# A change to a kernel

A Trainium2 kernel in raw Bass. Each change is traced through the code before it is run; then its result is given, and at the end why.

## The inputs

From the reference program:

~~~python
kernel_name = 'mk_adaln_d2_jaxref_r8_4572e6'
~~~

The reference program's inputs, by name, type and shape:

~~~text
L0_attn_x: float32 [2, 1024, 128]
L0_attn_W_r: float32 [128, 128]
L0_attn_b_r: float32 [128]
L0_attn_W_k: float32 [128, 128]
L0_attn_b_k: float32 [128]
L0_attn_W_v: float32 [128, 128]
L0_attn_b_v: float32 [128]
L0_attn_W_td: float32 [128, 128]
L0_attn_b_td: float32 [128]
L0_attn_global_decay: float32 [128]
L0_ffn_wqkv: float32 [2, 128, 1536]
L0_ffn_q_scale: float32 [2, 64]
L0_ffn_k_scale: float32 [2, 64]
L0_ffn_wo: float32 [2, 512, 128]
L0_ffn_ln_g: float32 [2, 128]
L0_ffn_ln_b: float32 [2, 128]
L0_ffn_w1: float32 [2, 128, 682]
L0_ffn_b1: float32 [2, 682]
L0_ffn_w2: float32 [2, 341, 128]
L0_ffn_b2: float32 [2, 128]
L0_c: float32 [2, 128]
L0_wmod: float32 [128, 768]
L1_attn_nu_log: float32 [64]
L1_attn_theta_log: float32 [64]
L1_attn_gamma_log: float32 [64]
L1_attn_B_re: float32 [64, 128]
L1_attn_B_im: float32 [64, 128]
L1_attn_C_re: float32 [128, 64]
L1_attn_C_im: float32 [128, 64]
L1_attn_D: float32 [128, 128]
L1_ffn_router_w: float32 [8, 128]
L1_ffn_router_bias: float32 [8]
L1_ffn_sw1: float32 [128, 256]
L1_ffn_sw3: float32 [128, 256]
L1_ffn_sw2: float32 [256, 128]
L1_ffn_ew1: float32 [8, 128, 128]
L1_ffn_ew2: float32 [8, 128, 128]
L1_c: float32 [2, 128]
L1_wmod: float32 [128, 768]
~~~

## The kernel

This version passes the check below. Parts that the changes do not touch are left out, as marked.

~~~python
from contextlib import ExitStack
import numpy as np
import concourse.bass as bass
from concourse import mybir
F32 = mybir.dt.float32
BF16 = mybir.dt.bfloat16
I32 = mybir.dt.int32
ALU = mybir.AluOpType
ACT = mybir.ActivationFunctionType
AX = mybir.AxisListType
P = 128
B, T = 2, 1024
NTOK = B * T
NT = NTOK // P
GW = 512
NG = NTOK // GW
GPB = NG // B
TPG = GW // P
LAYERS = 2
H, DH = 8, 64
W = 64
INNER = H * DH
HID = 341
HCH = [(0, 128), (128, 128), (256, 85)]
NE = 8
SEQ = 16
NCH = T // SEQ
PASSES = 4
EPS = 1e-5
TWO_PI = 6.283185
V_BR, V_BK, V_BV, V_BTD, V_GD = range(5)
V_LNG, V_LNB, V_B2 = 5, 7, 9
V_B1 = 11
V_C = 23
V_NU, V_TH, V_GAM, V_SGN = 27, 28, 29, 30
NV = 31
SA, CA, GA, SB, CB, GB = range(6)
class Steps:
    def __init__(self, eng, sem):
        self.eng, self.sem, self.base, self.n = eng, sem, 0, 0
    def did(self, ins):
        ins.then_inc(self.sem, 1)
        self.n += 1
    def sync(self):
        self.eng.wait_ge(self.sem, self.base + self.n)
    def one(self, ins):
        self.did(ins)
        self.sync()
    def enter(self, i, per):
        self.start, self.per = self.base + self.n, per
        self.base, self.n = self.start + i * per, 0
    def leave(self, times):
        assert self.n == self.per, (self.n, self.per)
        self.base, self.n = self.start + times * self.per, 0
def program(nc, a, out):
    with ExitStack() as ctx:
        def sb(name, shape, dt=F32):
            return ctx.enter_context(nc.sbuf_tensor(name, shape, dt))
        def ps(name, shape):
            return ctx.enter_context(nc.psum_tensor(name, shape, F32))
        def sem(name):
            return ctx.enter_context(nc.semaphore(name))
# ... lines 63 to 78 left out
        before = sb("before", [P, NE, NE])
# ... lines 80 to 129 left out
        hg = sb("hg", [P, 3, GW])
        vst = sb("vst", [P, B, NCH])
        cend = sb("cend", [P, B, NCH])
        cnt = sb("cnt", [P, 32])
# ... lines 134 to 156 left out
        def gsl(g):
            return slice(g * GW, (g + 1) * GW)
        def bof(g):
            return g // GPB
        def ln_no(stage, g):
            return stage * NG + g
        def stat_bank(n):
            if n >= 4 * NG:
                bank = psS[:, 1, :] if late_order[n - 4 * NG][0] else psT0[:, :]
            else:
                bank = psS[:, 0, :] if n // NG == 1 and n % 2 else psT0[:, :]
            return bank.rearrange("p (n d) -> p n d", n=TPG)
        def stat_flat(n):
            return stat_bank(n).rearrange("p n d -> p (n d)")
        def w2_bank(l, g):
            return psT0[:, :] if g == NG - 1 and l + 1 < LAYERS else psQK[:, 1, :]
        def out_bank(n):
            return psO[:, 1, :] if n >= 4 * NG and late_order[n - 4 * NG][0] else psT1[:, :]
# ... lines 175 to 177 left out
        def late_ln(kind, g):
            return 4 * NG + late_order.index((kind, g))
        def bank_before(n):
            if n < 4 * NG + 2:
                return n
            kind = late_order[n - 4 * NG][0]
            return max([4 * NG + k + 1 for k in range(n - 4 * NG) if late_order[k][0] == kind], default=4 * NG)
        def passed(l, i):
            return l * (NT - 1) + i + 1
        def tile(i):
            return slice(i * P, (i + 1) * P) if isinstance(i, int) else bass.ds(i * P, P)
        def some(count):
            return not (isinstance(count, int) and count <= 0)
        UNR = 3
# ... lines 192 to 241 left out
            def ln_norm(n, src=None):
                act.wait_ge(s["ln_rstd"], n + 1)
                if n >= 2:
                    act.wait_ge(s["ln_t2"], n - 1)
                src = stat_bank(n) if src is None else src
                for k in range(TPG):
                    act.activation(lnx[:, n % 2, k, :], src[:, k, :], ACT.Identity, bias=nmr[:, n % 2, k:k + 1],
                                   scale=rst[:, n % 2, k:k + 1]).then_inc(s["ln_norm"], 1)
            def ln_out(n, dst, scale, bias):
                act.wait_ge(s["ln_t2"], n + 1)
                act.activation(dst, out_bank(n), ACT.Identity, bias=bias, scale=scale).then_inc(s["ln_out"], 1)
            def mixer_norm(g):
                ln_norm(ln_no(0, g), xt[:, g * TPG:(g + 1) * TPG, :])
            def mixer_out(g):
                act.wait_ge(s["xT_fill"], g + 1)
                act.activation(x_cm[:, gsl(g)], psT0[:, :], ACT.Copy).then_inc(s["xT_evac"], 1)
                if g == 0:
                    act.wait_ge(s["mod_sc"], 1)
                b = bof(g)
                ln_out(ln_no(0, g), hsA[:, gsl(g)], mod[:, 0, CA, b:b + 1], mod[:, 0, SA, b:b + 1])
# ... lines 262 to 278 left out
            def stack_out(g):
                b = bof(g)
                ln_out(ln_no(1, g), z[:, gsl(g)], mod[:, 0, CB, b:b + 1], mod[:, 0, SB, b:b + 1])
# ... lines 282 to 286 left out
            def squares(n, part):
                act.wait_ge(s["qk_mm"], 2 * n + part + 1)
                if some(n):
                    act.wait_ge(s["ssq_done"], 2 * n - 1 + part)
                act.activation(sq[:, part * INNER:(part + 1) * INNER], psQK[:, part, :], ACT.Square).then_inc(s["sq_done"], 1)
            def four(bank):
                return bank[:, :].rearrange("p (c t) -> p c t", c=4)
            def v_copy(l, i, u):
                n = l * NT + i
                act.wait_ge(s["v_fill"], n + 1)
                src = psT1[:, :].rearrange("p (h d) -> p h d", h=H)
                if some(i - 1):
                    act.wait_ge(s["va_up"], passed(l, i - 2))
                act.activation(vB[:, u, :, 0:DH], src, ACT.Copy).then_inc(s["v_evac"], 1)
            def v_low(n, u):
                act.wait_ge(s["v_evac"], n + 1)
                act.activation(vA[0:64, u, :, 0:DH], vB[0:64, u, :, 0:DH], ACT.Copy).then_inc(s["va_low"], 1)
            def qk_copy(n, u):
                act.wait_ge(s["qT_fill"], n + 1)
                qd = qTp[:, :, :].rearrange("p (c e) t -> p c e t", e=2)
                for e in range(2):
                    r = slice(64 * e, 64 * e + 64)
                    act.activation(qd[r, :, e, :], four(psT0)[r], ACT.Copy).then_inc(s["qT_evac"], 1)
                act.wait_ge(s["kT_fill"], n + 1)
                act.activation(kT2[:, :, u::2, :], psT1[:, :].rearrange("p (c w t) -> p c w t", c=4, w=2),
                               ACT.Copy).then_inc(s["kT_evac"], 1)
            def exps(n, hb):
                act.wait_ge(s["negmax"], 2 * n + hb + 1)
                for h in range(4 * hb, 4 * hb + 4):
                    act.activation(prob[:, h, :], psS[:, hb, (h % 4) * P:(h % 4 + 1) * P], ACT.Exp,
                                   bias=nmx[:, h:h + 1]).then_inc(s["p_ready"], 1)
# ... lines 318 to 334 left out
            def mlp_ln_out(l, g):
                ln_out(ln_no(2 + l, g), hn[:, g % 2, :], vec[:, V_LNG + l:V_LNG + l + 1], vec[:, V_LNB + l:V_LNB + l + 1])
            def mlp_gelus(l, g):
                for j, (o, m) in enumerate(HCH):
                    if j == 1 and g + 1 < NG:
                        ln_norm(ln_no(2 + l, g + 1))
                    k = (l * NG + g) * 3 + j
                    act.wait_ge(s["g_mm"], k + 1)
                    if k >= 2:
                        act.wait_ge(s["hg_done"], k - 1)
                    c = V_B1 + 6 * l + 3 + j
                    act.activation(gel[0:m, k % 2, :], psS[0:m, k % 2, :], ACT.Gelu, bias=vec[0:m, c:c + 1]).then_inc(s["gelu_done"], 1)
# ... lines 347 to 378 left out
            def lru_out(g):
                b = bof(g)
                ln_out(late_ln(0, g), hn[:, g % 2, :], mod[:, 1, CA, b:b + 1], mod[:, 1, SA, b:b + 1])
            def expert_out(g):
                b = bof(g)
                ln_out(late_ln(1, g), hsA[:, gsl(g)], mod[:, 1, CB, b:b + 1], mod[:, 1, SB, b:b + 1])
# ... lines 385 to 414 left out
        def _(pool):
# ... lines 416 to 421 left out
            def copy(dst, src):
                return pool.tensor_scalar(dst, src, 1.0, 0.0, ALU.mult, ALU.add)
            def alone(k):
                pool.tensor_tensor(zeros2[:, k:k + 1], zeros[:, 0:1], zeros[:, 1:2], ALU.add)
            def ln_rstd(n):
                pool.wait_ge(s["ln_var"], n + 1)
                if n >= 2:
                    pool.wait_ge(s["ln_norm"], TPG * (n - 1))
                own.one(pool.tensor_tensor(rst[:, n % 2, :], mv[:, n % 2, :, 1], half[:, 0:TPG], ALU.pow))
                pool.tensor_tensor(nmr[:, n % 2, :], nmean[:, n % 2, :], rst[:, n % 2, :], ALU.mult).then_inc(s["ln_rstd"], 1)
# ... lines 432 to 447 left out
            for dst, src in ((4, V_NU), (5, V_TH), (6, V_GAM)):
                own.did(pool.tensor_tensor(sc[:, dst:dst + 1], fr[:, 0:1], vec[:, src:src + 1], ALU.pow))
            own.did(pool.tensor_tensor(sc[:, 0:1], fr[:, 0:1], vec[:, V_BTD:V_BTD + 1], ALU.pow))
            own.did(pool.tensor_tensor(sc[:, 2:3], fr[:, 0:1], vec[:, V_GD:V_GD + 1], ALU.pow))
            own.one(pool.tensor_scalar(fr[:, 1:2], vec[:, V_BTD:V_BTD + 1], 0.0, -T / 2, ALU.max, ALU.mult))
            own.one(pool.tensor_tensor(sc[:, 1:2], fr[:, 0:1], fr[:, 1:2], ALU.pow))
            own.did(pool.tensor_scalar(sc[:, 3:4], sc[:, 1:2], 1e-6, 0.0, ALU.mult, ALU.add))
            own.one(pool.tensor_scalar(fr[:, 2:3], sc[:, 4:5], -1.0, 0.0, ALU.mult, ALU.add))
            own.one(pool.tensor_tensor(sc[:, 7:8], fr[:, 0:1], fr[:, 2:3], ALU.pow))
            ln_rstd(ln_no(0, 0))
            ln_rstd(ln_no(0, 1))
            pool.wait_ge(s["mod_fin"], 1)
            copy(fr[:, 3:4], sc[:, 7:8]).then_inc(s["mod_sc"], 1)
            for g in range(2, NG):
                ln_rstd(ln_no(0, g))
            def current(g):
                c = gsl(g)
                pool.wait_ge(s["rcp_ready"], g + 1)
                own.one(pool.tensor_tensor(ekv[:, c], ekv[:, c], gek[:, c], ALU.mult))
                pool.wait_ge(s["r_ready"], g + 1)
                pool.tensor_tensor(ekv[:, c], ekv[:, c], rsg[:, c], ALU.mult).then_inc(s["cur_ready"], 1)
            for g in range(NG):
                pool.wait_ge(s["gek_ready"], g + 1)
                pool.wait_ge(s["sb_ready"], g + 1)
                pool.tensor_tensor(gek[:, gsl(g)], gek[:, gsl(g)], sbb[:, gsl(g)], ALU.add).then_inc(s["den_ready"], 1)
                if g:
                    current(g - 1)
            current(NG - 1)
            pool.wait_ge(s["ld_wa"], 64)
            rope_tables(0)
            pool.wait_ge(s["ld_lru"], 32)
            C1 = 1.0 / (2 * np.pi)
            CH = float(np.round(C1 * 4096 * 4) / (4096 * 4))
            CL = C1 - CH
            MAGIC = 1.5 * 2 ** 23
            th = sc[:, 5:6]
            def ts(dst, src, s1, s2, o0, o1):
                own.one(pool.tensor_scalar(dst, src, s1, s2, o0, o1))
            def tt(dst, x0, x1, op):
                own.one(pool.tensor_tensor(dst, x0, x1, op))
            c = lambda i: fr[:, i:i + 1]
            ts(sc[:, 8:9], vec[:, V_SGN:V_SGN + 1], TWO_PI, 0.0, ALU.mult, ALU.add)
            ts(c(4), th, 4097.0, 0.0, ALU.mult, ALU.add)
            tt(c(5), c(4), th, ALU.subtract)
            tt(c(4), c(4), c(5), ALU.subtract)
            tt(c(5), th, c(4), ALU.subtract)
            ts(c(6), c(4), CH, 0.0, ALU.mult, ALU.add)
            ts(c(7), c(4), CL, 0.0, ALU.mult, ALU.add)
            ts(c(8), c(5), C1, 0.0, ALU.mult, ALU.add)
            tt(c(7), c(7), c(8), ALU.add)
            ts(c(8), c(6), 4096.0, MAGIC, ALU.mult, ALU.add)
            ts(c(8), c(8), -MAGIC, 1.0 / 4096, ALU.add, ALU.mult)
            tt(c(6), c(6), c(8), ALU.subtract)
            tt(c(9), c(6), c(7), ALU.add)
            ts(tcos[:, :], tvec, c(8), 0.0, ALU.mult, ALU.add)
            ts(tsin[:, :], tcos[:, :], MAGIC, -MAGIC, ALU.add, ALU.add)
            tt(tcos[:, :], tcos[:, :], tsin[:, :], ALU.subtract)
            ts(tsin[:, :], tvec, c(9), 0.0, ALU.mult, ALU.add)
            tt(tsin[:, :], tcos[:, :], tsin[:, :], ALU.add)
            ts(tcos[:, :], tsin[:, :], MAGIC, -MAGIC, ALU.add, ALU.add)
            tt(tsin[:, :], tsin[:, :], tcos[:, :], ALU.subtract)
            ts(tcos[:, :], tsin[:, :], 1.0, 0.25, ALU.mult, ALU.add)
            ts(tvec, tcos[:, :], MAGIC, -MAGIC, ALU.add, ALU.add)
            pool.tensor_tensor(tcos[:, :], tcos[:, :], tvec, ALU.subtract).then_inc(s["tabs_phase"], 1)
            ts(c(10), sc[:, 6:7], vec[:, V_SGN:V_SGN + 1], 1.0, ALU.mult, ALU.mult)
            ts(c(11), c(10), -1.0, 0.0, ALU.mult, ALU.add)
            ts(wcs[:, 0, :], wlru[:, 2, :], c(10), 0.0, ALU.mult, ALU.add)
            ts(wcs[:, 1, :], wlru[:, 3, :], c(11), 0.0, ALU.mult, ALU.add)
            for g in range(NG):
                ln_rstd(ln_no(1, g))
                if g == 1:
                    pool.wait_ge(s["x_mixed"], NG)
                    pool.memset(vAB[:, :, :, :].rearrange("p k u (h d) -> p (k u h) d", h=H)[:, :, DH:], 1.0).then_inc(s["init"], 1)
                    pool.wait_ge(s["init"], 5)
            def stage(l, i, u):
                n = l * NT + i
                if some(i - 1):
                    pool.wait_ge(s["v_fill"], n - 1)
                alone(u)
                pool.tensor_tensor(hst[:, u, :], hsA[:, tile(i)], zeros[:, :], ALU.add).then_inc(s["staged"], 1)
            def heads(x, part):
                return x[:, part * INNER:(part + 1) * INNER].rearrange("p (h d) -> p h d", h=H)
            def rope_sum(n, part):
                r = slice(part * INNER, (part + 1) * INNER)
                pool.wait_ge(s["rope_ab"], 4 * n + 2 * part + 2)
                pool.tensor_tensor(ra[:, r], ra[:, r], rb[:, r], ALU.add).then_inc(s["rope_c"], 1)
            def k_normed(n):
                pool.wait_ge(s["rope_c"], 2 * n + 2)
                pool.wait_ge(s["rn_ready"], n + 1)
                if some(n):
                    pool.wait_ge(s["kT_fill"], n)
                pool.tensor_tensor(heads(qkn, 1), heads(ra, 1), nw[:, 0, 8:16].unsqueeze(2).to_broadcast([P, H, DH]),
                                   ALU.mult).then_inc(s["k_ready"], 1)
            def pool_body(l, i, u, left=2):
                n = l * NT + i
                if left > 1:
                    stage(l, i + 2, u)
                if left:
                    rope_sum(n + 1, 0)
                    pool.wait_ge(s["rope_c"], 2 * n + 3)
                    pool.wait_ge(s["v_evac"], n + 1)
                    if some(n):
                        pool.wait_ge(s["pv_done"], n)
                    pool.tensor_tensor(vA[64:128, 1 - u, :, 0:DH], vB[64:128, u, :, 0:DH],
                                       zeros[64:128, 0:1].unsqueeze(2).to_broadcast([64, H, DH]), ALU.add).then_inc(s["va_up"], 1)
                    pool.wait_ge(s["va_up"], passed(l, i))
                    rope_sum(n + 1, 1)
                    k_normed(n + 1)
            for l in range(LAYERS):
                n = l * NT
                pool.wait_ge(s["hsA_ready"], 2 * NG * l + 2)
                stage(l, 0, 0)
                stage(l, 1, 1)
                for part in range(2):
                    rope_sum(n, part)
                k_normed(n)
                pool.wait_ge(s["hsA_ready"], 2 * NG * (l + 1))
                pool_body(l, 0, 0)
                pool_body(l, 1, 1)
                with pool.Fori(1, NT // 2 - 1) as r:
                    pool_body(l, 2 * r, 0)
                    pool_body(l, 2 * r + 1, 1)
                pool_body(l, NT - 2, 0, 1)
                if l + 1 < LAYERS:
                    pool.wait_ge(s["rope_ab"], 4 * NT * (l + 1))
                    rope_tables(l + 1)
                for g in range(NG):
                    ln_rstd(ln_no(2 + l, g))
            ln_rstd(late_ln(0, 0))
            ln_rstd(late_ln(0, 1))
            for g in range(NG):
                t = slice((g % GPB) * GW, (g % GPB + 1) * GW)
                pool.wait_ge(s["bu_half"], 2 * g + 2)
                pool.tensor_tensor(ra[:, 0:GW], ra[:, 0:GW], rb[:, 0:GW], ALU.add).then_inc(s["lru_a"], 1)
                pool.wait_ge(s["lru_g"], g + 1)
                if g:
                    pool.wait_ge(s["y_done"], g)
                pool.tensor_tensor(hg[:, 1, :], z[:, gsl(g)], tsin[:, t], ALU.mult).then_inc(s["lru_m2"], 1)
                if g:
                    ln_rstd(late_ln(1, g - 1))
                if g + 2 < NG:
                    ln_rstd(late_ln(0, g + 2))
            ln_rstd(late_ln(1, NG - 1))
            pool.wait_ge(s["pairs_ready"], 2)
            own.one(pool.tensor_tensor(big4, big4, before[:, :, :].unsqueeze(1).to_broadcast(sh4), ALU.mult))
            pool.tensor_tensor(big4, big4, big5, ALU.add).then_inc(s["better_ready"], 1)
        @block.vector
        def _(dve):
            own = Steps(dve, s["dve"])
            def ln_stats(n, src):
                if n >= 2:
                    dve.wait_ge(s["ln_norm"], TPG * (n - 1))
                for k in range(TPG):
                    own.did(dve.bn_stats(st6[:, k, :], src[:, k, :]))
                own.sync()
                for k in range(TPG):
                    own.did(dve.bn_aggr(mv[:, n % 2, k, :], st6[:, k, :]))
                own.sync()
                own.did(dve.tensor_scalar(nmean[:, n % 2, :], mv[:, n % 2, :, 0], -1.0, None, ALU.mult))
                dve.tensor_scalar(mv[:, n % 2, :, 1], mv[:, n % 2, :, 1], EPS, None, ALU.add).then_inc(s["ln_var"], 1)
            own.one(dve.memset(ph[:, :, :], 0.0))
            own.one(dve.memset(cnt[:, :], 0.0))
            dve.wait_ge(s["ld_c"], 64)
            dve.wait_ge(s["ld_x"], 16 * NG)
            ln_stats(ln_no(0, 0), xt[:, 0:TPG, :])
            ln_stats(ln_no(0, 1), xt[:, TPG:2 * TPG, :])
            dve.wait_ge(s["mod_mm"], 1)
            own.one(dve.tensor_copy(mod[:, :, :, :], psQK[:, 0, 0:24].rearrange("p (b k n) -> p b k n", b=2, k=6)))
            for k in (CA, CB):
                own.did(dve.tensor_scalar(mod[:, :, k, :], mod[:, :, k, :], 1.0, None, ALU.add))
            for k in (GA, GB):
                gk = mod[:, :, k, :]
                own.one(dve.tensor_scalar(modt[:, 0, :, 0:2], gk, 0.0, 2.0, ALU.is_ge, ALU.mult))
                own.did(dve.tensor_scalar(modt[:, 0, :, 2:4], modt[:, 0, :, 0:2], -1.0, None, ALU.add))
                own.one(dve.scalar_tensor_tensor(out=modt[:, 1, :, 0:2], in0=gk, scalar=-1.0, in1=gk, op0=ALU.mult, op1=ALU.max))
                own.one(dve.scalar_tensor_tensor(out=gk, in0=modt[:, 1, :, 0:2], scalar=0.25, in1=modt[:, 0, :, 2:4],
                                                 op0=ALU.max, op1=ALU.mult))
            own.sync()
            dve.tensor_copy(modt[:, 0, 0, 0:1], mod[:, 0, 0, 0:1]).then_inc(s["mod_fin"], 1)
            def ln(n):
                dve.wait_ge(s["ln_t1"], n - NG + 1)
                ln_stats(n, stat_bank(n))
            for g in range(2, NG):
                ln_stats(ln_no(0, g), xt[:, g * TPG:(g + 1) * TPG, :])
            for g in range(NG):
                c = gsl(g)
                dve.wait_ge(s["kv_mm"], 2 * g + 2)
                dve.wait_ge(s["ek_ready"], g + 1)
                dve.scalar_tensor_tensor(out=ekv[:, c], in0=psO[:, g % 2, :], scalar=vec[:, V_BV:V_BV + 1],
                                         in1=ek[:, c], op0=ALU.add, op1=ALU.mult).then_inc(s["ekv_ready"], 1)
                dve.wait_ge(s["ekv_ready"], g + 1)
                td = sc[:, 0:1].to_broadcast([P, GW])
                last = g * GW - 1
                first = g % GPB == 0
                dve.tensor_tensor_scan(sbb[:, c], td, ek[:, c], 0.0 if first else sbb[:, last:last + 1],
                                       ALU.mult, ALU.add).then_inc(s["sb_ready"], 1)
                own.did(dve.tensor_tensor_scan(sab[:, c], td, ekv[:, c], 0.0 if first else sab[:, last:last + 1],
                                               ALU.mult, ALU.add))
                own.sync()
                own.one(dve.scalar_tensor_tensor(out=ekv[:, c], in0=ekv[:, c], scalar=sc[:, 2:3], in1=sab[:, c],
                                                 op0=ALU.mult, op1=ALU.add))
                dve.wait_ge(s["den_ready"], g + 1)
                dve.reciprocal(gek[:, c], gek[:, c]).then_inc(s["rcp_ready"], 1)
            cur = ekv.rearrange("p (b c j) -> p b c j", b=B, c=NCH)
            def at(j):
                return ph[:, :, j:j + SEQ * (NCH - 1) + 1:SEQ]
            both = [own, Steps(dve, s["dve_b"])]
            def membrane_pass(steps):
                for j in range(SEQ):
                    for b in range(B):
                        steps[b].sync()
                        steps[b].did(dve.scalar_tensor_tensor(out=vst[:, b, :], in0=at(j)[:, b, :], scalar=-0.3,
                                                              in1=cur[:, b, :, j], op0=ALU.mult, op1=ALU.add))
                    for b in range(B):
                        steps[b].sync()
                        steps[b].did(dve.scalar_tensor_tensor(out=at(j + 1)[:, b, :], in0=at(j)[:, b, :], scalar=-1.0,
                                                              in1=vst[:, b, :], op0=ALU.is_lt, op1=ALU.subtract))
            dve.wait_ge(s["cur_ready"], NG)
            with dve.Fori(0, PASSES - 1) as k:
                for st in both:
                    st.enter(k, 2 * SEQ)
                membrane_pass(both)
            for st in both:
                st.leave(PASSES - 1)
                st.sync()
            own.one(dve.tensor_copy(cend[:, :, :], at(0)))
            membrane_pass(both)
            for st in both:
                st.sync()
            own.one(dve.tensor_tensor(cend[:, :, :], cend[:, :, :], at(0), ALU.not_equal))
            own.one(dve.tensor_reduce(cnt[:, 0:1], cend[:, :, :], AX.XY, ALU.add))
            own.one(dve.transpose(cntT[:, :], cnt[:, :]))
            for q in range(4):
                own.did(dve.tensor_reduce(cntf[0:1, q:q + 1], cntT[32 * q:32 * q + 1, :], AX.X, ALU.add))
            own.sync()
            own.one(dve.tensor_reduce(cntf[0:1, 4:5], cntf[0:1, 0:4], AX.X, ALU.add))
            own.one(dve.tensor_copy(cnti[0:1, 0:1], cntf[0:1, 4:5]))
            changed = dve.value_load(cnti[0:1, 0:1], min_val=0, max_val=P * B * NCH)
            with dve.If(changed != 0):
                again = [Steps(dve, s["fallback"]), Steps(dve, s["fallback_b"])]
                with dve.Fori(0, NCH) as k:
                    for st in again:
                        st.enter(k, 2 * SEQ)
                    membrane_pass(again)
                for st in again:
                    st.leave(NCH)
                    st.sync()
            for g in range(NG):
                b, o = bof(g), (g % GPB) * GW
                own.one(dve.tensor_scalar(ekv[:, gsl(g)], ph[:, b, 1 + o:1 + o + GW], -1.0, mod[:, 0, GA, b:b + 1],
                                          ALU.is_lt, ALU.mult))
                dve.wait_ge(s["xT_evac"], g + 1)
                dve.tensor_tensor(x_cm[:, gsl(g)], x_cm[:, gsl(g)], ekv[:, gsl(g)], ALU.add).then_inc(s["x_mixed"], 1)
            dve.wait_ge(s["x_mixed"], NG)
            def shifted(dst, src, g, name):
                o = g * GW
                dve.tensor_copy(dst[0:64, o:o + GW], src[0:64, o:o + GW]).then_inc(s[name], 1)
                w = GW - (g % GPB == GPB - 1)
                dve.tensor_copy(dst[64:128, o + 1:o + 1 + w], src[64:128, o:o + w]).then_inc(s[name], 1)
            own.did(dve.memset(hsA[64:128, T:T + 1], 0.0))
            own.did(dve.memset(hsA[64:128, 0:1], 0.0))
            own.did(dve.memset(hsM[64:128, T:T + 1], 0.0))
            own.did(dve.memset(hsM[64:128, 0:1], 0.0))
            own.sync()
            ln(ln_no(1, 0))
            ln(ln_no(1, 1))
            for g in range(NG):
                if g + 2 < NG:
                    ln(ln_no(1, g + 2))
                dve.wait_ge(s["ln_out"], ln_no(1, g) + 1)
                shifted(hsA, z, g, "hsA_ready")
            def heads(x):
                return x.rearrange("p (h d) -> p h d", h=H)
            def rope_product(n, slot, part, c):
                r = slice(part * INNER, (part + 1) * INNER)
                dve.wait_ge(s["sq_done"], 2 * n + part + 1)
                if some(n):
                    dve.wait_ge(s[("q_ready", "k_ready")[part]], n)
                if c == 0:
                    i = dve.tensor_tensor(heads(ra[:, r]), heads(psQK[:, part, :]),
                                          rope[:, slot, 2 * part, :].unsqueeze(1).to_broadcast([P, H, DH]), ALU.mult)
                else:
                    i = dve.tensor_tensor(rb[:, r].rearrange("p (h a d) -> p h a d", h=H, a=2),
                                          psQK[:, part, :].rearrange("p (h a d) -> p h a d", h=H, a=2)[:, :, ::-1, :],
                                          rope[:, slot, 2 * part + 1, :].rearrange("p (a d) -> p a d", a=2).unsqueeze(1)
                                          .to_broadcast([P, H, 2, DH // 2]), ALU.mult)
                i.then_inc(s["rope_ab"], 1)
            y, y2 = nw[:, 2, :], nw[:, 1, :]
            def norm_first(n, slot):
                for part in range(2):
                    dve.wait_ge(s["sq_done"], 2 * n + part + 1)
                    dve.tensor_reduce(nw[:, 1, 8 * part:8 * part + 8], heads(sq[:, part * INNER:(part + 1) * INNER]),
                                      AX.X, ALU.add).then_inc(s["ssq_done"], 1)
                dve.wait_ge(s["ssq_done"], 2 * n + 2)
                own.did(dve.tensor_scalar(y2, y2, 1e-24, None, ALU.max))
                rope_product(n, slot, 0, 0)
                own.sync()
                own.did(dve.tensor_scalar(nwi[:, :], y2.bitcast(I32), 1, None, ALU.logical_shift_right))
                own.did(dve.tensor_scalar(nw[:, 3, :], y2, -0.5, None, ALU.mult))
                rope_product(n, slot, 0, 1)
                own.sync()
                own.did(dve.tensor_scalar(y.bitcast(I32), nwi[:, :], -1.0, float(0x5F3759DF), ALU.mult, ALU.add))
            def newton(n, k):
                own.sync()
                if k % 3 == 0:
                    own.did(dve.tensor_tensor(y2, y, y, ALU.mult))
                elif k % 3 == 1:
                    own.did(dve.tensor_tensor(y2, y2, nw[:, 3, :], ALU.mult))
                elif k < 3 * UNR - 1:
                    own.did(dve.scalar_tensor_tensor(out=y, in0=y2, scalar=1.5, in1=y, op0=ALU.add, op1=ALU.mult))
                else:
                    if some(n):
                        dve.wait_ge(s["k_ready"], n)
                    dve.scalar_tensor_tensor(out=nw[:, 0, :], in0=y2, scalar=1.5, in1=y, op0=ALU.add,
                                             op1=ALU.mult).then_inc(s["rn_ready"], 1)
            def norm_rest(n, slot, between):
                newton(n, 0)
                rope_product(n, slot, 1, 0)
                newton(n, 1)
                if between:
                    between()
                newton(n, 2)
                rope_product(n, slot, 1, 1)
                for k in range(3, 3 * UNR):
                    newton(n, k)
                dve.wait_ge(s["rn_ready"], n + 1)
                dve.wait_ge(s["rope_c"], 2 * n + 1)
                if some(n):
                    dve.wait_ge(s["qT_fill"], n)
                dve.tensor_tensor(heads(qkn[:, 0:INNER]), heads(ra[:, 0:INNER]),
                                  nw[:, 0, 0:8].unsqueeze(2).to_broadcast([P, H, DH]), ALU.mult).then_inc(s["q_ready"], 1)
            NORM_STEPS = 4 + 3 * UNR - 1
            def mid(l, g):
                n = l * NG + g
                dve.wait_ge(s["wo_done"], n + 1)
                dve.tensor_tensor(z[:, gsl(g)], z[:, gsl(g)], psQK[:, 0, :], ALU.add).then_inc(s["zmid"], 1)
                dve.wait_ge(s["zmid"], n + 1)
                shifted(hsM, z, g, "hsM_ready")
            def attn_body(l, i, left=2):
                n = l * NT + i
                def negmax(hb):
                    dve.wait_ge(s["s_done"], 2 * n + hb + 1)
                    dve.tensor_reduce(nmx[:, 4 * hb:4 * hb + 4], psS[:, hb, :].rearrange("p (h k) -> p h k", h=4),
                                      AX.X, ALU.max, negate=True).then_inc(s["negmax"], 1)
                negmax(0)
                if left:
                    norm_rest(n + 1, i + 1, lambda: negmax(1))
                else:
                    negmax(1)
                    mid(l, 0)
                if left > 1:
                    norm_first(n + 2, i + 2)
                ov = psO[:, :, 0:4 * (DH + 1)].rearrange("p b (h d) -> p b h d", h=4)
                dve.wait_ge(s["pv_done"], n + 1)
                own.one(dve.reciprocal(orc[:, :].rearrange("p (b h) -> p b h", b=2), ov[:, :, :, DH]))
                if some(n):
                    dve.wait_ge(s["oT_fill"], n)
                dve.tensor_tensor(osb[:, :].rearrange("p (b h d) -> p b h d", b=2, h=4), ov[:, :, :, 0:DH],
                                  orc[:, :].rearrange("p (b h) -> p b h", b=2).unsqueeze(3).to_broadcast([P, 2, 4, DH]),
                                  ALU.mult).then_inc(s["o_norm"], 1)
            for l in range(LAYERS):
                if l == 0:
                    dve.wait_ge(s["rope_ready"], 8)
                    norm_first(0, 0)
                norm_rest(l * NT, 0, None)
                norm_first(l * NT + 1, 1)
                attn_body(l, 0)
                attn_body(l, 1)
                with dve.Fori(1, NT // 2 - 1) as r:
                    own.enter(r - 1, 2 * (NORM_STEPS + 1))
                    attn_body(l, 2 * r)
                    attn_body(l, 2 * r + 1)
                own.leave(NT // 2 - 2)
                attn_body(l, NT - 2, 1)
                attn_body(l, NT - 1, 0)
                def gated(g, j):
                    o, m = HCH[j]
                    n = l * NG + g
                    k = n * 3 + j
                    dve.wait_ge(s["gelu_done"], k + 1)
                    dve.wait_ge(s["a_mm"], k + 1)
                    if n:
                        dve.wait_ge(s["w2_done"], n)
                    c = V_B1 + 6 * l + j
                    dve.scalar_tensor_tensor(out=hg[0:m, j, :], in0=psO[0:m, k % 2, :], scalar=vec[0:m, c:c + 1],
                                             in1=gel[0:m, k % 2, :], op0=ALU.add, op1=ALU.mult).then_inc(s["hg_done"], 1)
                ln(ln_no(2 + l, 0))
                mid(l, 1)
                for g in range(NG):
                    n = l * NG + g
                    if g + 1 < NG:
                        ln(ln_no(2 + l, g + 1))
                    gated(g, 0)
                    gated(g, 1)
                    gated(g, 2)
                    if g + 2 < NG:
                        mid(l, g + 2)
                    if g == NG - 1:
                        if l + 1 < LAYERS:
                            dve.wait_ge(s["rope_ready"], 8 * (l + 2))
                            norm_first((l + 1) * NT, 0)
                        else:
                            ln(late_ln(0, 0))
                    dve.wait_ge(s["w2_done"], n + 1)
                    dve.scalar_tensor_tensor(out=z[:, gsl(g)], in0=w2_bank(l, g), scalar=vec[:, V_B2 + l:V_B2 + l + 1],
                                             in1=z[:, gsl(g)], op0=ALU.add, op1=ALU.add).then_inc(s["z_ready"], 1)
                    dve.wait_ge(s["z_ready"], n + 1)
                    if l + 1 < LAYERS:
                        shifted(hsA, z, g, "hsA_ready")
                    else:
                        b = bof(g)
                        dve.scalar_tensor_tensor(out=x_cm[:, gsl(g)], in0=z[:, gsl(g)], scalar=mod[:, 0, GB, b:b + 1],
                                                 in1=x_cm[:, gsl(g)], op0=ALU.mult, op1=ALU.add).then_inc(s["x_mixed"], 1)
            dve.wait_ge(s["x_mixed"], 2 * NG)
            ln(late_ln(0, 1))
            for g in range(NG):
                b = bof(g)
                t = slice((g % GPB) * GW, (g % GPB + 1) * GW)
                dve.wait_ge(s["bu_mm"], 2 * g + 1)
                if g == 0:
                    dve.wait_ge(s["tabs_ready"], 2)
                else:
                    dve.wait_ge(s["lru_g"], g)
                dve.tensor_tensor(ra[:, 0:GW], psS[:, 0, :], tcos[:, t], ALU.mult).then_inc(s["bu_half"], 1)
                dve.wait_ge(s["bu_mm"], 2 * g + 2)
                dve.tensor_tensor(rb[:, 0:GW], psO[:, 0, :], tsin[:, t], ALU.mult).then_inc(s["bu_half"], 1)
                if g:
                    ln(late_ln(1, g - 1))
                dve.wait_ge(s["lru_a"], g + 1)
                last = g * GW - 1
                dve.tensor_tensor_scan(z[:, gsl(g)], sc[:, 7:8].to_broadcast([P, GW]), ra[:, 0:GW],
                                       0.0 if g % GPB == 0 else z[:, last:last + 1], ALU.mult, ALU.add).then_inc(s["lru_g"], 1)
                dve.wait_ge(s["lru_g"], g + 1)
                if g:
                    dve.wait_ge(s["y_done"], g)
                dve.tensor_tensor(hg[:, 0, :], z[:, gsl(g)], tcos[:, t], ALU.mult).then_inc(s["lru_m1"], 1)
                if g + 2 < NG:
                    ln(late_ln(0, g + 2))
                dve.wait_ge(s["y_done"], g + 1)
                dve.scalar_tensor_tensor(out=x_cm[:, gsl(g)], in0=psQK[:, 0, :], scalar=mod[:, 1, GA, b:b + 1],
                                         in1=x_cm[:, gsl(g)], op0=ALU.mult, op1=ALU.add).then_inc(s["xmid_ready"], 1)
            ln(late_ln(1, NG - 1))
            def compare_scores():
                dve.wait_ge(s["sig_done"], 1)
                own.one(dve.tensor_tensor(sel, sg, rbias[:, :].unsqueeze(1).to_broadcast([P, NT, NE]), ALU.add))
                for pairs, op in ((big4, ALU.is_equal), (big5, ALU.is_gt)):
                    dve.tensor_tensor(pairs, sel.unsqueeze(2).to_broadcast(sh4), sel.unsqueeze(3).to_broadcast(sh4),
                                      op).then_inc(s["pairs_ready"], 1)
            def weigh_experts():
                dve.wait_ge(s["better_ready"], 1)
                own.one(dve.tensor_reduce(sel, big4, AX.X, ALU.add))
                own.one(dve.tensor_scalar(sel, sel, 1.5, None, ALU.is_lt))
                own.one(dve.tensor_tensor(comb, sel, sg, ALU.mult))
                own.one(dve.tensor_reduce(den, comb, AX.X, ALU.add))
                dn2 = sq[:, 3 * P + NT:3 * P + 2 * NT]
                dn3 = sq[:, 3 * P + 2 * NT:3 * P + 3 * NT]
                own.did(dve.tensor_scalar(dn2, den, 1e-9, None, ALU.is_gt))
                own.one(dve.tensor_scalar(den, den, 1e-9, None, ALU.add))
                own.one(dve.reciprocal(den, den))
                own.one(dve.tensor_tensor(den, den, dn2, ALU.mult))
                own.did(dve.tensor_scalar(dn3, dn2, -0.5, 0.5, ALU.mult, ALU.add))
                own.one(dve.tensor_tensor(comb, comb, den.unsqueeze(2).to_broadcast([P, NT, NE]), ALU.mult))
                own.one(dve.tensor_tensor(sel, sel, dn3.unsqueeze(2).to_broadcast([P, NT, NE]), ALU.mult))
                dve.tensor_tensor(comb, comb, sel, ALU.add).then_inc(s["comb_ready"], 1)
                dve.wait_ge(s["comb_ready"], 1)
                dve.wait_ge(s["gb_mm"], 2)
# ... lines 914 to 930 left out
            for g in range(NG):
                for e in range(NE):
# ... lines 933 to 935 left out
                    for j in range(TPG):
# ... lines 937 to 941 left out
                        else:
                            own.did(i)
                    own.sync()
                    dve.wait_ge(s["ey_used"], NG + k + 1)
# ... lines 946 to 953 left out
            def four(dst, src):
                for k in range(TPG):
                    i = pe.transpose(dst[:, k * P:(k + 1) * P], src(k), ident[:, :])
                return i
            def ln_t1(n, src):
                if n > 2 * NG:
                    pe.wait_ge(s["ln_norm"], TPG * bank_before(n))
                four(stat_flat(n), lambda k: src[:, k * P:(k + 1) * P]).then_inc(s["ln_t1"], 1)
            def ln_t2(n):
                pe.wait_ge(s["ln_norm"], TPG * (n + 1))
                if n:
                    pe.wait_ge(s["ln_out"], bank_before(n))
                four(out_bank(n), lambda k: lnx[:, n % 2, k, :]).then_inc(s["ln_t2"], 1)
            pe.wait_ge(s["ld_c"], 64)
            pe.wait_ge(s["ld_x"], 16 * NG)
            def mixer_turn(g):
                if g:
                    pe.wait_ge(s["xT_evac"], g)
                four(psT0, lambda k: xt[:, g * TPG + k, :]).then_inc(s["xT_fill"], 1)
            def receptance(g):
                if g >= 2:
                    pe.wait_ge(s["r_ready"], g - 1)
                if g == 0:
                    pe.wait_ge(s["mod_fin"], 1)
                mm(psQK[:, g % 2, :], wrkv[:, 0, :], hsA[:, gsl(g)], start=True, stop=True).then_inc(s["r_mm"], 1)
# ... lines 979 to 1013 left out
            def proj_qk(n, u, part):
                pe.wait_ge(s["staged"], n + 1)
                if some(n):
                    pe.wait_ge(s["rope_ab"], 4 * n - 2 + 2 * part)
                    pe.wait_ge(s["sq_done"], 2 * n - 1 + part)
                mm(psQK[:, part, :], hst[:, u, :], wqkv[:, part * INNER:(part + 1) * INNER], start=True,
                   stop=True).then_inc(s["qk_mm"], 1)
            def proj_v(n, u, first=False):
                if not first:
                    pe.wait_ge(s["pT_evac"], 2 * n - 1)
                mm(psT1[:, :], hst[:, u, :], wqkv[:, 2 * INNER:3 * INNER], start=True, stop=True).then_inc(s["v_fill"], 1)
            def turn_qk(n, first=False):
                pe.wait_ge(s["q_ready"], n + 1)
                if not first:
                    pe.wait_ge(s["pT_evac"], 2 * n)
                four(psT0, lambda k: qkn[:, k * P:(k + 1) * P]).then_inc(s["qT_fill"], 1)
                pe.wait_ge(s["k_ready"], n + 1)
                pe.wait_ge(s["v_evac"], n + 1)
                four(psT1, lambda k: qkn[:, INNER + k * P:INNER + (k + 1) * P]).then_inc(s["kT_fill"], 1)
# ... lines 1033 to 1045 left out
            def out_proj(l, g):
                if g:
                    pe.wait_ge(s["zmid"], l * NG + g)
                for c in range(4):
                    i = mm(psQK[:, 0, :], wo[:, c, :], oT[:, c, gsl(g)], start=(c == 0), stop=(c == 3))
                i.then_inc(s["wo_done"], 1)
# ... lines 1052 to 1089 left out
            def late_t1(kind, g):
                if kind == 0:
                    pe.wait_ge(s["x_mixed"], NG + g + 1)
                else:
                    pe.wait_ge(s["xmid_ready"], g + 1)
                ln_t1(late_ln(kind, g), x_cm[:, gsl(g)])
# ... lines 1096 to 1117 left out
                def turn(g):
                    pe.wait_ge(s["hsM_ready"], 2 * (l * NG + g + 1))
                    ln_t1(ln_no(2 + l, g), hsM[:, gsl(g)])
# ... lines 1121 to 1158 left out
            def router(g):
                pe.wait_ge(s["ln_out"], late_ln(1, g) + 1)
                for n in range(g * TPG, (g + 1) * TPG):
                    i = mm(psQK[:, 1, n * NE:(n + 1) * NE], hsA[:, n * P:(n + 1) * P], wrt[:, :], start=True, stop=True)
                i.then_inc(s["rt_mm"], 1)
# ... lines 1164 to 1214 left out
            def expert_up(k):
                g, e = divmod(k, NE)
                if k >= 2:
                    pe.wait_ge(s["eh_act"], k - 1)
                mm(psQK[:, k % 2, :], ew1[:, e, :], hsA[:, gsl(g)], start=True, stop=True).then_inc(s["eh_mm"], 1)
# ... lines 1220 to 1261 left out
    before = np.broadcast_to((np.arange(NE)[None, :] < np.arange(NE)[:, None]).astype(np.float32), (P, NE, NE))
# ... lines 1263 to 1268 left out
    def pad(v):
        return np.concatenate([v, np.zeros(P - v.shape[0], np.float32)])
    def col(n):
        return np.asarray(i[n])
# ... lines 1273 to 1302 left out
def kernel(**inputs):
    import concourse.bacc as _bacc
    from concourse.bass_utils import run_bass_kernel_spmd as _run
    nc = _bacc.Bacc("TRN2", target_bir_lowering=False, num_devices=1)
    arrays = layout(inputs)
    args = {n: nc.dram_tensor(f"in_{n}", v.shape, mybir.dt.from_np(v.dtype), kind="ExternalInput").ap() for n, v in arrays.items()}
    out = nc.dram_tensor("out_0", (B, T, P), F32, kind="ExternalOutput").ap()
    program(nc, args, out)
    r = _run(nc, [{f"in_{n}": v for n, v in arrays.items()}], core_ids=[0])
    return r.results[0]["out_0"]
~~~

## The check

Each version is built for the chip and then run in the instruction-level simulator with its race detector on. The run must end, and the outputs must be finite and agree with the reference within bounds. A version can fail by a data race, a semaphore race, a deadlock, NaN or inf, wrong values, a read of memory that it has not written, or a refusal by the build. The simulator fills memory that was never written with NaN and refuses most reads of bytes that still belong to an earlier tile.

## Change 1, to the kernel above

~~~diff
--- before.py
+++ after.py
@@ -652,6 +652,7 @@
             def at(j):
                 return ph[:, :, j:j + SEQ * (NCH - 1) + 1:SEQ]
             both = [own, Steps(dve, s["dve_b"])]
+            both[1].did(dve.memset(vst[:, 1, :], 0.0))
             def membrane_pass(steps):
                 for j in range(SEQ):
                     for b in range(B):
@@ -685,6 +686,8 @@
             changed = dve.value_load(cnti[0:1, 0:1], min_val=0, max_val=P * B * NCH)
             with dve.If(changed != 0):
                 again = [Steps(dve, s["fallback"]), Steps(dve, s["fallback_b"])]
+                for b in range(B):
+                    again[b].did(dve.memset(vst[:, b, :], 0.0))
                 with dve.Fori(0, NCH) as k:
                     for st in again:
                         st.enter(k, 2 * SEQ)
@@ -692,12 +695,18 @@
                 for st in again:
                     st.leave(NCH)
                     st.sync()
-            for g in range(NG):
+            def add_spikes(g):
                 b, o = bof(g), (g % GPB) * GW
                 own.one(dve.tensor_scalar(ekv[:, gsl(g)], ph[:, b, 1 + o:1 + o + GW], -1.0, mod[:, 0, GA, b:b + 1],
                                           ALU.is_lt, ALU.mult))
                 dve.wait_ge(s["xT_evac"], g + 1)
                 dve.tensor_tensor(x_cm[:, gsl(g)], x_cm[:, gsl(g)], ekv[:, gsl(g)], ALU.add).then_inc(s["x_mixed"], 1)
+            add_spikes(0)
+            add_spikes(1)
+            ln(ln_no(1, 0))
+            add_spikes(2)
+            ln(ln_no(1, 1))
+            add_spikes(3)
             dve.wait_ge(s["x_mixed"], NG)
             def shifted(dst, src, g, name):
                 o = g * GW
@@ -709,8 +718,6 @@
             own.did(dve.memset(hsM[64:128, T:T + 1], 0.0))
             own.did(dve.memset(hsM[64:128, 0:1], 0.0))
             own.sync()
-            ln(ln_no(1, 0))
-            ln(ln_no(1, 1))
             for g in range(NG):
                 if g + 2 < NG:
                     ln(ln_no(1, g + 2))
~~~

### Trace

1. The diff, hunk by hunk.
 - Hunk 1: one memset of `vst[:, 1, :]`, counted on `dve_b` through `both[1]`.
 - Hunk 2: inside `dve.If`, two memsets of `vst[:, b, :]`, counted on `fallback` and `fallback_b`.
 - Hunk 3: the spike loop becomes `add_spikes(g)`. It touches `ekv`, `ph`, `mod`, `x_cm`, `xT_evac`, `x_mixed` and `own`. Statistics 4 and 5 go between calls 1/2 and 2/3.
 - Hunk 4: the old `ln(ln_no(1, 0))` and `ln(ln_no(1, 1))`, which stood after the hsA/hsM memsets, go away.

2. Does the extra `dve_b` step break the loop counts? After the memset, n=1 and base=0. `enter(k, 32)` gives start=1 and base=1+32k. At k=0, j=0, b=1, `steps[b].sync()` waits for 1, which is the memset. Each j then does two steps per b, so n=32 at the end. At k=1 the first wait is 33, equal to 1+32. At k=2 it is 65. `leave(3)` checks 32==32 and sets base=97; `st.sync()` waits for 97. The last pass goes to 129. The counts agree.

3. Does the memset collide with the first write of `vst[:, 1, :]`? That write follows the wait for 1, so it is ordered. Half 0 has no memset, but at j=0 the first instruction writes `vst[:, 0, :]` in full, and it is read only after another `steps[0].sync()`. Nothing unwritten is read in either half, and the engine and memory are the same as for the existing memsets.

4. The fallback branch. Before it, both members of `both` are synced, so the last reads of `vst` are complete. Each `again[b]` gets n=1, then start=1 and base=1+32k. The first trip waits for 1, a middle trip (k=32) for 1025, and `leave(NCH)` with NCH=64 sets 1+2048=2049. The memset and the first overwrite are ordered per b. No later printed wait uses these two semaphores, so a skipped branch leaves nothing short.

5. Names. `ln`, `ln_stats` and `own` are defined above the new calls. `b` and `o` are local to `add_spikes`. The values written by each call are those of the old loop body.

6. Can the DVE wait inside `ln(4)` be met? It waits `ln_t1 >= 1`, while x_mixed has reached only 2. PE must transpose x_cm group 0 with `x_mixed` at most 2. The PE lines for stage 1 (979 to 1013) are left out, so its threshold is not printed; the later form `pe.wait_ge(s["x_mixed"], NG + g + 1)` counts group by group. With a threshold of g+1, transpose 0 needs 1 and transpose 1 needs 2, both reached before `ln(4)`. `ln(5)` waits `ln_t1 >= 2` with x_mixed at 3. A threshold of NG would be a cycle, but no printed line sets one for PE.

7. The other waits of `ln_stats`. For n=4 it needs `ln_norm >= 12`, for n=5 `ln_norm >= 16`. These are norms 0..3 of stage 0, whose results hsA were consumed before `cur_ready` reached 4. Neither depends on the outstanding spikes.

8. Pool's side. `ln_rstd(4)` needs ln_var 5, and `ln_rstd(5)` needs 6, given after `add_spikes(2)`. Only then comes `pool.wait_ge(s["x_mixed"], NG)`. DVE reaches `add_spikes(3)` without needing anything from Pool, so no cycle forms. The vAB memset stays behind x_mixed=4.

9. PSUM. Statistic 4 uses psT0, statistic 5 psS bank 0. Could psT0 still hold an x transpose that ACT reads for `add_spikes(2)` or (3)? Those only wait `xT_evac >= 3` and 4. In `mixer_out(g)` the evacuation precedes the stage-0 hsA output that receptance needs, and `cur_ready` at NG was waited for earlier. All four evacuations are therefore complete.

10. Data newly concurrent. ACT may now write `z[:, gsl(0)]` through `stack_out(0)` while DVE does spikes 3 on `ekv`, `ph`, `x_cm`. PE reads x_cm groups 0 and 1 while DVE writes groups 2 and 3: disjoint columns. Whether z shares bytes with ekv or ph is in allocation lines left out; nothing printed shows it.

11. Same-engine hazards. `ln_stats` syncs between bn_stats and bn_aggr, and its last two instructions touch nmean and mv only. The next `own.one` waits for the nmean step. st6 is reused in `ln(5)` after the bn_aggr sync of `ln(4)`.

12. Removed place. The hsA/hsM memsets still follow the wait for x_mixed=NG, and `own.sync()` still precedes `shifted(hsA, z, 0, ...)`. Statistics 6 and 7 follow in the loop, so ln_var keeps the order 4, 5, 6, 7.

13. Weighing. No printed line yields a fault. The riskiest new access is DVE's read of psT0 in `ln(4)` before spikes 2 and 3, closed by `dve.wait_ge(s["ln_t1"], n - NG + 1)`. The residual risks are an unseen x_mixed threshold in PE and unseen aliasing of z. The forecast is a pass.

Verdict before the run: it passes the check (chance of passing: 75 in 100).

### Result

The version passed the check.

## Why change 1 passed

A near version failed with a data race:

~~~text
RaceCondition: Single-core race (core 0)
WRITE(vst) without proper synchronization with prior op WRITE(vst) which is DVE instruction #75, but this WRITE is only synchronized with DVE instructions through #74.
Prior Instruction I-1714 : DVE Memset out=[dt.float32@vst_set:[[128, 128], [1, 128]]] mode=Const constant=0  update:S[dve_b]++1
[cut]
~~~

From that version to this one:

~~~diff
--- before.py
+++ after.py
@@ -653,5 +653,5 @@
                 return ph[:, :, j:j + SEQ * (NCH - 1) + 1:SEQ]
             both = [own, Steps(dve, s["dve_b"])]
-            both[1].did(dve.memset(vst[:, :, :], 0.0))
+            both[1].did(dve.memset(vst[:, 1, :], 0.0))
             def membrane_pass(steps):
                 for j in range(SEQ):
@@ -696,5 +696,5 @@
                     st.leave(NCH)
                     st.sync()
-            for g in range(NG):
+            def add_spikes(g):
                 b, o = bof(g), (g % GPB) * GW
                 own.one(dve.tensor_scalar(ekv[:, gsl(g)], ph[:, b, 1 + o:1 + o + GW], -1.0, mod[:, 0, GA, b:b + 1],
@@ -702,4 +702,10 @@
                 dve.wait_ge(s["xT_evac"], g + 1)
                 dve.tensor_tensor(x_cm[:, gsl(g)], x_cm[:, gsl(g)], ekv[:, gsl(g)], ALU.add).then_inc(s["x_mixed"], 1)
+            add_spikes(0)
+            add_spikes(1)
+            ln(ln_no(1, 0))
+            add_spikes(2)
+            ln(ln_no(1, 1))
+            add_spikes(3)
             dve.wait_ge(s["x_mixed"], NG)
             def shifted(dst, src, g, name):
@@ -713,6 +719,4 @@
             own.did(dve.memset(hsM[64:128, 0:1], 0.0))
             own.sync()
-            ln(ln_no(1, 0))
-            ln(ln_no(1, 1))
             for g in range(NG):
                 if g + 2 < NG:
~~~

The easiest place to break was the new memset ahead of `membrane_pass(both)`. Each half of `vst` has its own counter: `steps[0]` is `own`, and `steps[1]` counts on `dve_b`. The memset is counted by `both[1].did(...)`, so the first `steps[0].sync()` does not cover it and the first `steps[1].sync()` does. In this version it writes `vst[:, 1, :]`, and the first writer of that half follows `steps[1].sync()`, which waits for `dve_b` at 1.

The near version wrote `vst[:, :, :]` with the same single increment. At j=0, b=0 the write of `vst[:, 0, :]` follows only `steps[0].sync()`, which says nothing about that memset. The message names that memset by its `S[dve_b]++1` and its 128-column output. It says the second write is synchronized only through #74, while the memset is #75. The second writer is cut off; the b=0 write is likely.

The deciding rule comes from the message: two Vector writes to the same bytes need a wait or an explicit drain that covers the first. The Trainium skill's Vector engine page measures a same-engine read-after-write without a semaphore as unsafe, but not this write-after-write.

Moving `ln(ln_no(1, 0))` and `ln(ln_no(1, 1))` between the spike calls also passed. `ln` still waits on `ln_t1` for 1 and 2.

On a chip. No chip run of this version is shown, and a pass in the simulator leaves that open.

The trace in hindsight. The forecast was right. Steps 2 and 3 decided it: the wait for 1 on `dve_b` covers the memset of half 1, and half 0 has no memset before the loop. Recounted, 33, 65, 97 and 129 hold, as do 1025 and 2049 in the fallback and 12 and 16 for `ln_norm`. Step 13 ranked the `psT0` read as riskiest, whereas the near version failed at `vst`, which step 3 had closed. Steps 6 and 10 rested on left-out lines: the Tensor side's `x_mixed` threshold and the allocation of `z`. The pass settles both for the simulator: no cycle and no reported overlap.

To carry over. When an instruction is added to Vector code that keeps separate counters for separate halves of a buffer, check that a wait that covers it, or an explicit drain, comes before the next writer of every byte it touches, bytes outside the half whose counter it increments included.
